# A change to a kernel

A Trainium2 kernel in raw Bass. Each change is traced through the code before it is run; then its result is given, and at the end why.

## The inputs

From the reference program:

~~~python
kernel_name = 'mk_gnn_resnorm_d4_gnn_r8_4f521a'
~~~

The reference program's inputs, by name, type and shape:

~~~text
x: float32 [12500, 64]
src: int32 [200000]
dst: int32 [200000]
edge_attr_16: float32 [200000, 16]
edge_attr_64: float32 [200000, 64]
L0_gnn_W_edge: float32 [16, 1]
L0_gnn_b_edge: float32 [1]
L0_gnn_W_node: float32 [64, 64]
L0_gnn_b_node: float32 [64]
L1_gnn_W_filter: float32 [64, 192]
L1_gnn_b_filter: float32 [64]
L1_gnn_gamma_filter: float32 [64]
L1_gnn_beta_filter: float32 [64]
L1_gnn_W_core: float32 [64, 192]
L1_gnn_b_core: float32 [64]
L1_gnn_gamma_core: float32 [64]
L1_gnn_beta_core: float32 [64]
L2_gnn_W: float32 [64, 64]
L2_gnn_a: float32 [128]
L3_gnn_W1: float32 [64, 64]
L3_gnn_b1: float32 [64]
L3_gnn_W2: float32 [64, 64]
L3_gnn_b2: float32 [64]
~~~

## The kernel

This version passes the check below. Parts that the changes do not touch are left out, as marked.

~~~python
from collections import namedtuple
from contextlib import ExitStack
import concourse.bass as bass
from concourse import mybir
ALU = mybir.AluOpType
ACT = mybir.ActivationFunctionType
AX = mybir.AxisListType
F32 = mybir.dt.float32
BF16 = mybir.dt.bfloat16
I32 = mybir.dt.int32
P = 128
N = 12500
E = 200000
D = 64
K16 = 16
W = -(-N // P)
# ... lines 17 to 24 left out
G = 8
PAIR = 2 * G
S = -(-(T + W - 1) // P) * P
SB = S // P
ITER = S // PAIR
SPAD = S + 2 * PAIR
CHUNKS_S = 4
CH = S // CHUNKS_S
# ... lines 33 to 41 left out
D1 = D + 1
# ... lines 43 to 48 left out
def build(nc, x, src, dst, ea16, ea64, w_edge, b_edge, w_node, b_node,
          w_filter, b_filter, gamma_f, beta_f, w_core, b_core, gamma_c, beta_c,
          w_att, a_att, w1, b1, w2, b2, out):
    with ExitStack() as ctx:
# ... lines 53 to 62 left out
        y_stash = dram("y_stash", (2 * ITER, P, G * 2 * D))
        h_stash = dram("h_stash", (2 * ITER, P, G * D2))
        x_n = sb("x_n", [P, W, D])
        acc_w = sb("acc_w", [P, W + G, D1])
        acc = acc_w[:, 0:W, :]
        tab = sb("tab", [P, W, 2 * D])
        aux = sb("aux", [P, W, D1])
# ... lines 70 to 74 left out
        win_s, row_s, rel_s, rel2_s = (place_s[k * 32:k * 32 + 1, :] for k in range(4))
        buf_a = sb("buf_a", [P, 2, G, 2 * D])
        buf_b = sb("buf_b", [P, 2, G, 2 * D])
        buf_c = sb("buf_c", [P, 2, G, 2 * D])
        buf_d = sb("buf_d", [P, 2, G, 2 * D])
# ... lines 80 to 93 left out
        ident = sb("ident", [P, P])
# ... lines 95 to 112 left out
        bn_col = sb("bn_col", [P, 8])
        bn = sb("bn", [P, 2, 2 * D])
# ... lines 115 to 117 left out
        ot_b = buf_d[:, 0, :, :].rearrange("p u f -> p (u f)").bitcast(BF16).rearrange("p (b u f) -> p b u f", b=2, u=G)
        def split_rows(buf, k):
            return buf[:, k, :, :].rearrange("p u f -> p (u f)").bitcast(BF16)[:, 0:G * D3].rearrange("p (u f) -> p u f", f=D3)
        g_rows = [split_rows(buf_b, k) for k in range(2)] + [split_rows(buf_c, k) for k in range(2)]
        g_hot = buf_a[:, 0, :, :].rearrange("p u f -> p (u f)").bitcast(BF16).rearrange("p (b u f) -> p b u f", b=2, u=G)
        g_sum = [buf_d[:, k, :, 0:D] for k in range(2)]
        att_ring = aux_flat[:, 2 * G * P:2 * G * P + RING * G * D2].rearrange("p (q u f) -> p q u f", q=RING, u=G)
        att_rows = [att_ring[:, q, :, :] for q in range(RING)]
        sq = aux_flat[:, G * P:3 * G * P].rearrange("p (b u f) -> p b u f", b=2, u=G)
        ea_s = aux_flat[:, 3 * G * P:5 * G * P].rearrange("p (q u f) -> p q u f", q=4, u=G)
        acc_flat = acc_w[:, :, :].rearrange("p a b -> p (a b)")
        stat = acc_flat[:, 0:2 * G * P].rearrange("p (k u f) -> p k u f", k=2, u=G)
        yv = acc_flat[:, 2 * G * P:4 * G * P].rearrange("p (b u f) -> p b u f", b=2, u=G)
# ... lines 131 to 140 stand in the diff
        l2b_hot, l2b_rows = [buf_a, hot2], [buf_c, buf_b]
        xt_at, xs_at = W * D1 - 2 * WPC * P, W * D1 - 2 * WPC * P - 2 * WPC * D
# ... lines 143 to 148 stand in the diff
        def regions(bank, n):
            return ps[:, bank:bank + 2, :].rearrange("p c (k f) -> p (c k) f", f=P)[:, :, 0:n]
        def by_bank(ap):
            return ap.rearrange("p (k c) f -> p c k f", c=2)
        src_t = buf_a[:, :, :, :].rearrange("p a b c -> p (a b) c")[:, 0:TB, :].bitcast(I32)
        dst_t = buf_b[:, :, :, :].rearrange("p a b c -> p (a b) c")[:, 0:TB, :].bitcast(I32)
        src_f = buf_c[:, :, :, :].rearrange("p a b c -> p (a b) c")[:, 0:TB, :]
        dst_f = buf_d[:, :, :, :].rearrange("p a b c -> p (a b) c")[:, 0:TB, :]
# ... lines 157 to 170 left out
        stage = buf_a[:, :, :, :].rearrange("p a b c -> p (a b) c")
        NAMES = [
            "passed",
# ... lines 174 to 252 left out
            "edges_in1",
            "edges_in2",
            "edges_in3",
            "y_stored0",
            "y_stored1",
# ... lines 258 to 279 stand in the diff
            "l2_scores",
            "l2_max",
            "l2_bank_free",
            "l2_max_kept",
            "h_stored0",
# ... lines 285 to 330 left out
        y_in = [s.l1b_y_in0, s.l1b_y_in1, s.l1b_y_in2, s.l1b_y_in3]
# ... lines 332 to 338 left out
        def bc(ap, shape):
            return ap.to_broadcast(shape)
        def step_slice(t, g):
            return t[:, bass.ds(g * G, G)]
        def step_col(t, g, u):
            return t[:, bass.ds(g * G + u, 1)]
        def load8(engine, table, g, top):
            _, v = nc.values_load_multi_w_load_instructions(
                table[:, bass.ds(g * G, G)], engines=(engine,), min_val=0, max_val=top,
                skip_runtime_bounds_check_because="the table's entries are clamped to it")
            return v
        def load1(engine, table, g, top):
            _, v = nc.values_load_multi_w_load_instructions(
                table[:, bass.ds(g * G, 1)], engines=(engine,), min_val=0, max_val=top,
                skip_runtime_bounds_check_because="the table's entries are clamped to it")
            return v[0]
        def one_hot(engine, to, g):
            return engine.tensor_tensor(to, bc(iota[:, :].unsqueeze(1), [P, G, P]),
                                        bc(step_slice(dst_s, g).unsqueeze(2), [P, G, P]), ALU.is_equal)
        def window(t, w, n, start=0):
            return t[:, bass.ds(w, 1), start:start + n].rearrange("p a b -> p (a b)")
        def blocks_of(c):
            first, last = max(c * CH - (W - 1), 0), c * CH + CH - 1
# ... lines 362 to 368 left out
        def _(sp):
# ... lines 370 to 402 left out
            for k, (gam, half) in enumerate(((gamma_c, 0), (gamma_f, 1), (beta_c, 0), (beta_f, 1))):
                sp.dma_start(bn_col[half * D:half * D + D, 2 + k // 2:3 + k // 2], gam.rearrange("(d a) -> d a", a=1)).then_inc(s.bias_loaded, 16)
# ... lines 405 to 416 left out
            tab_l = tab_flat[:, 0:W * D1].rearrange("p (w f) -> p w f", f=D1)
# ... lines 418 to 421 left out
            def store_tab(table, n, base):
                with sp.Fori(0, CHUNKS // 2) as i:
                    for k in range(2):
                        c = i * 2 + k
                        sp.wait_ge(s.stage_full, c + (base + 1))
                        sp.dma_start(table.rearrange("(p w) f -> p w f", p=P)[:, bass.ds(c * WPC, WPC), :],
# ... lines 428 to 432 left out
            def load_edges(g, q):
                starts = load8(mybir.EngineType.SP, row_s, g, E - P)
                for u in range(G):
                    sp.dma_start(ea_s[:, q, u, :], ea64[bass.ds(starts[u], P), :]).then_inc(e_in[q], 16)
            def l1_pair(i, half, first):
                for b in range(2):
                    g = i * 2 + b
                    sp.wait_ge(s.l1_transposed, g + 1)
                    sp.sem_inc(s.passed, 1)
                    load_edges(g + 4, 2 * half + b)
                if not first:
# ... lines 444 to 446 left out
                for b in range(2):
                    g = i * 2 + b
                    sp.wait_ge(s.l1_made, g + 1)
                    sp.dma_start(y_stash[bass.ds(g, 1), :, :].rearrange("a p f -> (a p) f"),
                                 buf_c[:, b, :, :].rearrange("p u f -> p (u f)")).then_inc(y_out[b], 16)
# ... lines 452 to 455 left out
            with sp.Fori(1, ITER // 2) as i:
                for half in range(2):
                    l1_pair(i * 2 + half, half, False)
            for b in range(2):
                sp.wait_ge(y_out[b], ITER * 16)
# ... lines 461 to 472 stand in the diff
                    g = i * RING + q
                    rows_landed(sp, i, q, 1)
                    sp.dma_start(h_stash[bass.ds(g, 1), :, :].rearrange("a p f -> (a p) f"),
                                 att_rows[q].rearrange("p u f -> p (u f)")).then_inc(h_stored[q], 16)
                    sp.wait_ge(h_stored[q], i * 16 + 16)
                    sp.sem_inc(s.passed, 1)
                    sp.wait_ge(s.l2_scores, g + 1)
                    sp.sem_inc(s.l2_rows_used, 1)
            with sp.Fori(0, ITER // 2) as i:
                for q in range(4):
                    g = i * 4 + q
                    sp.wait_ge(s.l2b_rows_used, g + 1)
                    sp.dma_start(l2b_h[q // 2][:, q % 2, :, :].rearrange("p u f -> p (u f)"),
                                 h_stash[bass.ds(g, 1), :, :].rearrange("a p f -> (a p) f")).then_inc(h_in[q], 16)
# ... lines 487 to 498 left out
        def _(pool):
# ... lines 500 to 506 left out
            runs = SROWS * D1 // P // ZEROS
            for k in range(LANES):
                pool.dma_start(lane_tab[k].rearrange("(p r) f -> p (r f)", p=P).rearrange("p (a z) -> p a z", z=ZEROS),
                               bc(zeros[:, :].unsqueeze(1), [P, runs, ZEROS])).then_inc(fill[k], 16)
            with pool.Fori(0, ITER) as i:
                for b in range(2):
                    g = i * 2 + b
                    pool.wait_ge(s.l0_sums_copied, g + 3)
                    pool.sem_inc(s.passed, 1)
                    for u in range(G):
                        k = u % LANES
                        pool.wait_ge(fill[k], i * 64 + (16 + 32 * b + 16 * (u // LANES)))
                        pool.sem_inc(s.l0_landed if u == LANES - 1 else s.passed, 1)
                        pool.indirect_dma_start(lane_tab[k][:, :], bass.IndirectOffsetOnAxis(ap=idx[:, b, u:u + 1], axis=0),
                                                rows[:, b, u, 0:D1], None, compute_op=ALU.add).then_inc(fill[k], 16)
# ... lines 522 to 524 left out
            def gathers(table, to, idx_ready, free):
                with pool.Fori(0, TURNS) as i:
                    for q in range(RING):
                        pool.wait_ge(idx_ready, i * RING + (q + 1))
                        pool.sem_inc(s.passed, 1)
                        pool.wait_ge(free, i * RING + (q + 1))
                        pool.sem_inc(s.passed, 1)
                        for u in range(G):
                            pool.indirect_dma_start(to[q][:, u, :], None, table[:, :],
# ... lines 534 to 552 stand in the diff
            gathers(gcn_tab[0], g_rows, s.g0_indices, s.g0_rows_used)
            pool.wait_ge(s.gcn_stored, 64)
            gathers(gcn_tab[1], g_rows, s.g1_indices, s.g1_rows_used)
        @block.scalar
        def _(act):
            act.wait_ge(s.weights_loaded, 16 * 9)
            act.wait_ge(s.gate_lin, 1)
            act.activation(gate_t, gate_t, ACT.Sigmoid, bias=be_c[:, 0:1]).then_inc(s.gate_done, 1)
            act.wait_ge(s.wt_made, 1)
            act.activation(wt[:, 0:TE], ps[:, 6, 0:TE], ACT.Copy).then_inc(s.wt_copied, 1)
            for h in range(2):
                act.activation(wte[h * D:h * D + D, h, :], ps[h * D:h * D + D, 6, TE:TE + 2 * D], ACT.Copy).then_inc(s.wt_copied, 1)
            act.activation(wt[0:D, TA:TA + D], wsm[0:D, WA:WA + D], ACT.Copy).then_inc(s.wt_copied, 1)
            act.activation(xt[1][0:D, 0:D], ps[0:D, 7, 0:D], ACT.Copy).then_inc(s.wt_copied, 1)
            act.wait_ge(s.wa_made, 1)
            act.activation(wt[0:D, TA + D:TA + D2], ps[0:D, 7, D:D2], ACT.Copy).then_inc(s.wt_copied, 1)
            def node_copies(base, view):
                def x_copy(c, k):
                    act.activation(xs[k], view[:, bass.ds(c * WPC, WPC), :], ACT.Copy).then_inc(s.node_xs, 1)
                def xt_copy(c, k):
                    act.wait_ge(s.node_xt, c + (base + 1))
                    act.wait_ge(s.node_products, c + (base + 1))
                    act.activation(xt[k], ps[0:D, 2 * k:2 * k + 2, :].rearrange("p a b -> p (a b)")[:, 0:WPC * P],
# ... lines 576 to 578 left out
                with act.Fori(0, CHUNKS // 2 - 1) as i:
# ... lines 580 to 586 left out
            def l0_gates_copy(g, b):
                act.wait_ge(s.l0_gates, g + 1)
                act.activation(buf_d[:, b, :, :], regions(2 * b, P), ACT.Copy).then_inc(s.l0_gates_copied, 1)
            def l0_rows_copy(g, b):
# ... lines 591 to 594 left out
                act.activation(rows[:, b, :, 0:D1], regions(4 + 2 * b, D1), ACT.Copy).then_inc(s.l0_sums_copied, 1)
            l0_gates_copy(0, 0)
            with act.Fori(0, ITER - 1) as i:
# ... lines 598 to 610 left out
            def next_indices(i, q, ready, conv):
                rows_landed(act, i, q, conv)
                act.activation(idx[:, q, :], src_s[:, bass.ds(i * (RING * G) + (RING * G + q * G), G)], ACT.Copy).then_inc(ready, 1)
# ... lines 614 to 617 left out
            def l1_copies(g, b):
                act.wait_ge(s.l1_transposed, g + 1)
                act.activation(buf_d[:, b, :, :].rearrange("p u f -> p (u f)"), ps[:, b, :].bitcast(BF16), ACT.Copy)
                act.activation(buf_a[:, b, 0:4, :].rearrange("p u f -> p (u f)"), ps[:, 2 + b, :], ACT.Copy).then_inc(s.l1_trans_copied, 1)
            for b in range(2):
                l1_copies(b, b)
            with act.Fori(0, TURNS) as i:
# ... lines 625 to 628 left out
                        q = 2 * half + b
                        next_indices(i, q, s.l1_indices, 0)
                        act.wait_ge(s.l1_masked, i * RING + (q + 1))
                        act.wait_ge(s.l1_sq_added, i * RING + (q + 1))
                        act.activation(sq[:, b, :, :], yv[:, b, :, :], ACT.Square).then_inc(s.l1_squared, 1)
# ... lines 634 to 648 stand in the diff
            act.wait_ge(s.l1_indices, RING * (TURNS + 1))
            indices(s.l2_indices)
            with act.Fori(0, TURNS) as i:
                for q in range(RING):
                    next_indices(i, q, s.l2_indices, 1)
            def l2b_copies(i, half):
                for b in range(2):
                    act.wait_ge(s.l2b_transposed, i * 2 + (b + 1))
                    act.activation(ot_b[:, b, :, :].rearrange("p u f -> p (u f)"), ps[:, b, :].bitcast(BF16), ACT.Copy).then_inc(s.l2b_trans_copied, 1)
# ... lines 658 to 662 left out
            def l2b_turn(i, half, later):
                act.wait_ge(s.l2b_args, i + 1)
                act.activation(ex[:, :, :], tmp_c[:, 2:4, :], ACT.Exp).then_inc(s.l2b_weights, 1)
# ... lines 666 to 671 left out
            with act.Fori(0, ITER // 2 - 1) as i:
# ... lines 673 to 675 left out
            act.activation(ex[:, :, :], tmp_c[:, 2:4, :], ACT.Exp).then_inc(s.l2b_weights, 1)
            act.wait_ge(s.elu_in, 1)
            act.activation(scratch, scratch, ACT.Exp).then_inc(s.elu_out, 1)
# ... lines 679 to 689 left out
            with act.Fori(0, TURNS) as i:
# ... lines 691 to 697 left out
            with act.Fori(0, TURNS) as i:
# ... lines 699 to 704 left out
        def _(pe):
            pe.wait_ge(s.consts_made, 1)
            pe.wait_ge(s.key_ready, 1)
            for b in range(TB):
                last = pe.matmul(region(b, P), bc(key[:, b:b + 1], [P, P]), ident[:, :], start=True, stop=True)
            last.then_inc(s.key_rows, 1)
            pe.wait_ge(s.weights_loaded, 16 * 9)
            i64 = ident[0:D, 0:D]
            wps = ps[:, 6, :]
# ... lines 714 to 719 left out
            pe.matmul(ps[0:D, 7, 0:D], wsm[0:D, WA:WA + D], i64, start=True, stop=True).then_inc(s.wt_made, 1)
            pe.wait_ge(s.wt_copied, 5)
            pe.matmul(ps[0:D, 7, D:D2], xt[1][0:D, 0:D], a2[:, :], start=True, stop=True).then_inc(s.wa_made, 1)
# ... lines 723 to 764 left out
            def l0_rows(g, b):
                pe.wait_ge(s.l0_sources, g + 1)
                pe.wait_ge(s.l0_gates_copied, g + 1)
                for u in range(G):
                    last = pe.matmul(region(8 * b + u, P), bc(srcg[:, b, u:u + 1], [P, P]), ident[:, :], start=True, stop=True)
                last.then_inc(s.l0_source_rows, 1)
            def l0_gates(g, b):
                pe.wait_ge(s.l0_gated_hot, g + 1)
                pe.wait_ge(s.l0_same, g + 1)
                for u in range(G):
                    last = pe.matmul(region(8 * b + u, P), buf_a[:, b, u, :], buf_b[:, b, u, :], start=True, stop=True)
                last.then_inc(s.l0_gates, 1)
            def l0_sums(g, b):
                ws = load8(mybir.EngineType.PE, win_s, g, W - 1)
                pe.wait_ge(s.l0_gates_copied, g + 3)
                pe.wait_ge(s.l0_sums_copied, g + 1)
                for u in range(G):
                    o = 16 + 8 * b + u
                    pe.matmul(region(o, D1)[:, D:D1], buf_b[:, b, u, :], step_col(valid_s, g, u), start=True, stop=True)
                    last = pe.matmul(region(o, D), buf_d[:, b, u, :], window(tab, ws[u], D), start=True, stop=True)
# ... lines 785 to 792 left out
            with pe.Fori(0, ITER - 1) as i:
# ... lines 794 to 800 left out
            def l1_transposes(turn, q, g):
                b = q % 2
                pe.wait_ge(e_in[q], turn * (G * 16) + G * 16)
                pe.wait_ge(s.l1_hot, g + 1)
                ob_ps = ps[:, b, :].bitcast(BF16)
                for u in range(G):
                    pe.transpose(ob_ps[:, u * P:u * P + P], ob[:, b, u, :], ident_b[:, :])
                for u in range(G // 2):
                    last = pe.transpose(ps[:, 2 + b, u * P:u * P + P],
                                        ea_s[:, q, 2 * u:2 * u + 2, :].rearrange("p a f -> p (a f)"), ident[:, :])
# ... lines 811 to 813 left out
            def l1_products(g, b):
                ws = load8(mybir.EngineType.PE, win_s, g, W - 1)
                pe.wait_ge(s.l1_trans_copied, g + 1)
                pe.wait_ge(s.l1_bank_free, g + 1)
                for u in range(G):
                    o = region(16 + 8 * b + 4 * (u % 2) + u // 2, P)
                    pe.matmul(o, buf_d[:, b, u, :], window(tab, ws[u], P), start=True, stop=False)
                    last = pe.matmul(o, buf_a[:, b, u // 2, :], wte[:, u % 2, :], start=False, stop=True)
                last.then_inc(s.l1_products, 1)
            with pe.Fori(0, ITER // 2) as i:
                for half in range(2):
                    for b in range(2):
                        l1_products(i * 4 + (2 * half + b), b)
                        l1_transposes(i + half, 2 * (1 - half) + b, i * 4 + (2 * half + b + 2))
            pe.wait_ge(s.l1_sq_added, 2 * ITER + 2)
            for k in range(2):
# ... lines 830 to 839 stand in the diff
                              bc(ident_b[:, 0:n].unsqueeze(1), [P, 4, n]), start=True, stop=False, skip_group_check=True)
                rel = load8(mybir.EngineType.PE, rel_s, g, (G - 1) * P)
                for u in range(G):
                    last = pe.matmul(ps_flat[:, bass.ds(rel[u] + bank * 512, n)], left[:, u, :], right[:, u, 0:n],
                                     start=False, stop=True, skip_group_check=True)
                return last
            def aggregate(left_ready, conv, free, done):
                with pe.Fori(0, TURNS) as i:
                    for q in range(RING):
# ... lines 849 to 852 left out
                        for c in range(4):
                            pe.matmul(ps[:, 4 * (q % 2) + c, :].rearrange("p (k f) -> p k f", f=P), zero_b[:, :],
                                      bc(ident_b[:, :].unsqueeze(1), [P, 4, P]), start=True, stop=False, skip_group_check=True)
                        rel = load8(mybir.EngineType.PE, rel2_s, g, (G - 1) * 2 * P)
                        for u in range(G):
# ... lines 858 to 870 stand in the diff
                for q in range(RING):
                    b = q % 2
                    g = i * RING + q
                    rows_landed(pe, i, q, 1)
                    pe.wait_ge(s.l2_not_hot, g + 1)
                    pe.wait_ge(s.l2_bank_free, g + 1)
                    for u in range(G):
                        pe.matmul(region(8 * b + u, P), buf_a[:, b, u, :], ident[:, :], start=True, stop=False)
                        last = pe.matmul(region(8 * b + u, P), bc(att_rows[q][:, u, D1:D2], [P, P]), ident[:, :], start=False, stop=True)
                    last.then_inc(s.l2_scores, 1)
            pe.wait_ge(s.max_done, 1)
            def l2b_transposes(g, q):
                pe.wait_ge(s.l2b_hot, g + 1)
                for u in range(G):
                    last = pe.transpose(ps[:, q % 2, :].bitcast(BF16)[:, u * P:u * P + P], ob4[:, q, u, :], ident_b[:, :])
                last.then_inc(s.l2b_transposed, 1)
            def l2b_targets(g, b):
                ws = load8(mybir.EngineType.PE, win_s, g, W - 1)
                pe.wait_ge(s.l2b_trans_copied, g + 1)
                for u in range(G):
                    last = pe.matmul(ps[:, 2, 6 * (b * G + u):6 * (b * G + u) + 6], ot_b[:, b, u, :], window(sums_b, ws[u], 6), start=True, stop=True)
                last.then_inc(s.l2b_targets, 1)
            def l2b_sums(g, half, b):
# ... lines 894 to 896 left out
                add_group(l2b_hot[half][:, b, :, :], l2b_rows[half][:, b, :, :], g, 4 + 2 * b, D1).then_inc(s.l2b_sums, 1)
# ... lines 898 to 908 left out
            with pe.Fori(0, ITER // 2 - 1) as i:
# ... lines 910 to 921 left out
        def _(dve):
            count = [0]
            def link(ins):
                count[0] += 1
                ins.then_inc(s.dve_done, 1)
                dve.wait_ge(s.dve_done, count[0])
# ... lines 928 to 931 left out
            link(dve.tensor_scalar(ident[:, :], iota[:, :], ids[:, 0:1], None, ALU.is_equal))
            link(dve.tensor_copy(ident_b[:, :], ident[:, :]))
            link(dve.tensor_scalar(below[:, :], iota[:, :], ids[:, 0:1], None, ALU.is_lt))
            link(dve.tensor_scalar(trash[:, :], ids[:, 0:1], float(TRASH), None, ALU.add))
# ... lines 936 to 956 left out
            dve.tensor_tensor(key[:, :], key[:, :], ids[:, :], ALU.add).then_inc(s.key_ready, 1)
# ... lines 958 to 998 left out
            for c in range(CHUNKS_S):
# ... lines 1000 to 1006 left out
                dve.tensor_copy(gate_s[:, at], ps[:, 2, 0:CH]).then_inc(s.steps_made, 1)
# ... lines 1008 to 1024 left out
            def to_tab0(c, k):
                for k0, k1 in ((0, 4), (4, 7)):
                    last = dve.tensor_tensor(tab[:, bass.ds(c * WPC + k0, k1 - k0), 0:D], products(4, k0, k1, k)[:, :, 0:D],
# ... lines 1028 to 1035 left out
            with dve.Fori(0, ITER) as i:
                for b in range(2):
# ... lines 1038 to 1059 left out
                    dve.tensor_tensor(idxf[:, b, :], tmp_c[:, b, :], srcg[:, b, :], ALU.add).then_inc(s.l0_rows_known, 1)
                    dve.wait_ge(s.l0_rows_known, g + 1)
                    assert k == KL0
            def norm(t, n, ready=None):
# ... lines 1064 to 1068 left out
                dve.tensor_scalar(col_a[:, :], col_a[:, :], 1.0 / D, EPS, ALU.mult, ALU.add).then_inc(s.norm_var, 1)
# ... lines 1070 to 1073 left out
                else:
                    for start, end in OUT_PARTS:
                        dve.tensor_tensor(x_n[:, start:end, :], t[:, start:end, :],
                                          bc(col_b[:, start:end].unsqueeze(2), [P, end - start, D]), ALU.mult).then_inc(ready, 1)
# ... lines 1078 to 1090 left out
            link(dve.tensor_tensor(sums_d, sums_d, bc(col_b[:, :].unsqueeze(2), [P, W, D]), ALU.mult))
            link(dve.tensor_tensor(sums_d, sums_d, x_n[:, :, :], ALU.add))
# ... lines 1093 to 1095 left out
            def to_src_tab(c, k):
                dve.wait_ge(s.stage_free, c + 1)
                for k0 in range(0, WPC, 2):
# ... lines 1099 to 1101 left out
                    last = dve.tensor_tensor(tab[:, bass.ds(c * WPC + k0, k1 - k0), :], pr[:, :, 2 * D:4 * D],
                                             bc(bias_d[:, :].unsqueeze(1), [P, k1 - k0, 2 * D]), ALU.add)
# ... lines 1104 to 1115 left out
            for b in range(2):
                one_hot(dve, ob[:, b, :, :], b).then_inc(s.l1_hot, 1)
            def l1_sums(i, half):
                for b in range(2):
                    g = i * RING + (2 * half + b)
                    dve.wait_ge(s.l1_transposed, g + 1)
                    one_hot(dve, ob[:, b, :, :], g + 2).then_inc(s.l1_hot, 1)
                for b in range(2):
# ... lines 1124 to 1128 left out
                    dve.tensor_tensor(by_bank(buf_c[:, b, :, :]), ps[:, 4 + 2 * b:6 + 2 * b, :].rearrange("p c (k f) -> p c k f", f=P),
                                      by_bank(l1_rows[q]), ALU.add).then_inc(s.l1_made, 1)
# ... lines 1131 to 1134 left out
                    dve.tensor_tensor(yv[:, b, :, :], buf_c[:, b, :, :], bc(step_slice(valid_s, g).unsqueeze(2), [P, G, P]),
                                      ALU.mult).then_inc(s.l1_masked, 1)
                    dve.wait_ge(s.l1_masked, g + 1)
                    dve.wait_ge(s.l1_added, g + 1)
                    dve.tensor_tensor(stat[:, 0, :, :], stat[:, 0, :, :], yv[:, b, :, :], ALU.add).then_inc(s.l1_added, 1)
                for b in range(2):
# ... lines 1141 to 1143 left out
                    dve.tensor_tensor(stat[:, 1, :, :], stat[:, 1, :, :], sq[:, b, :, :], ALU.add).then_inc(s.l1_sq_added, 1)
            with dve.Fori(0, TURNS) as i:
# ... lines 1146 to 1149 left out
            scale, shift, gam, bet, mean, var, std = (bn_col[:, k:k + 1] for k in (0, 1, 2, 3, 5, 6, 7))
            link(dve.tensor_scalar(mean, ps[:, 4, 0:1], 1.0 / E, None, ALU.mult))
            link(dve.tensor_scalar(var, ps[:, 5, 0:1], 1.0 / E, None, ALU.mult))
            link(dve.tensor_tensor(scale, mean, mean, ALU.mult))
            link(dve.tensor_tensor(var, var, scale, ALU.subtract))
            dve.tensor_scalar(var, var, 0.0, EPS, ALU.max, ALU.add).then_inc(s.bn_var, 1)
            dve.wait_ge(s.bn_made, 1)
# ... lines 1157 to 1214 stand in the diff
            dve.sem_inc(s.node_in, 1)
            link(dve.memset(stage[:, 0:2 * WPC, D:D1], 1.0))
            def to_att_tab(c, k):
                dve.wait_ge(s.stage_free, c + (CHUNKS + 1))
                for k0, k1 in ((0, 4), (4, 7)):
# ... lines 1220 to 1222 left out
                    last_stage = dve.tensor_copy(to[:, :, D1:D2], pr[:, :, D:D1])
                    last = dve.tensor_copy(sums[:, bass.ds(c * WPC + k0, k1 - k0), 0:1], pr[:, :, D1:D2])
# ... lines 1225 to 1231 left out
            with dve.Fori(0, ITER) as i:
                for b in range(2):
                    g = i * 2 + b
                    for u in range(G):
                        last = dve.tensor_scalar(buf_a[:, b, u, :], iota[:, :], step_col(dst_s, g, u), -BIG, ALU.not_equal, ALU.mult)
                    last.then_inc(s.l2_not_hot, 1)
                for b in range(2):
                    g = i * 2 + b
                    ws = load8(mybir.EngineType.DVE, win_s, g, W - 1)
# ... lines 1241 to 1244 left out
                    for u in range(G):
                        m = mx[:, bass.ds(ws[u], 1)]
# ... lines 1247 to 1250 left out
            link(dve.tensor_tensor(col_a[:, :], mx[:, :], sc, ALU.add))
            link(dve.scalar_tensor_tensor(mxc, col_a[:, :], 0.2, col_a[:, :], ALU.mult, ALU.max))
            rest = col_b[:, :]
            for k, v in enumerate((sc, mxc)):
                for part in range(3):
                    v_b = sums_b[:, :, 2 * part + k:2 * part + k + 1].rearrange("p w a -> p (w a)")
                    link(dve.tensor_copy(v_b, v if part == 0 else rest))
                    if part < 2:
                        link(dve.tensor_tensor(rest, v if part == 0 else rest, v_b, ALU.subtract))
# ... lines 1260 to 1265 left out
            def l2b_scores(i, half, turn):
# ... lines 1267 to 1272 left out
                per_edge = ps[:, 2, 0:6 * PAIR].rearrange("p (v q k) -> p v k q", k=2, q=3)
# ... lines 1274 to 1276 left out
                chain(dve.tensor_reduce(st, per_edge, AX.X, ALU.add))
                for b in range(2):
                    dve.wait_ge(h_in[2 * half + b], turn * 16 + 16)
                chain(dve.tensor_tensor(score, l2b_h[half][:, :, :, D1:D2].rearrange("p b u a -> p (b u a)"),
                                        st[:, :, 0:1].rearrange("p v a -> p (v a)"), ALU.add))
# ... lines 1282 to 1285 left out
            def l2b_add(g, b):
                w0 = load1(mybir.EngineType.DVE, win_s, g, W - 1)
# ... lines 1288 to 1291 left out
            def l2b_pair(i, half, turn, first, last):
                l2b_scores(i, half, turn)
                if not last:
                    if not first:
                        dve.wait_ge(s.l2b_hot_copied, i * 2)
                    for b in range(2):
                        one_hot(dve, ob4[:, 2 * (1 - half) + b, :, :], i * 2 + (b + 2)).then_inc(s.l2b_hot, 1)
# ... lines 1299 to 1301 left out
                for b in range(2):
                    dve.tensor_tensor(l2b_rows[half][:, b, :, 0:D1], l2b_h[half][:, b, :, 0:D1],
                                      bc(ex[:, b, :].unsqueeze(2), [P, G, D1]), ALU.mult).then_inc(s.l2b_weighted, 1)
# ... lines 1305 to 1309 left out
            for b in range(2):
                one_hot(dve, ob4[:, b, :, :], b).then_inc(s.l2b_hot, 1)
# ... lines 1312 to 1332 left out
            def split(conv, scaled):
                for start, end in OUT_PARTS:
                    scaled(rest_d[:, start:end, :], start, end).then_inc(s.split_rest, 1)
                for part in range(2):
                    for h, (start, end) in enumerate(OUT_PARTS):
# ... lines 1338 to 1340 left out
                        dve.tensor_tensor(rest, rest, tab_b[:, start:end, part, :], ALU.subtract).then_inc(s.split_rest, 1)
            split(0, lambda to, start, end: dve.tensor_tensor(to, x_n[:, start:end, :], dinv_bc[:, start:end, :], ALU.mult))
            def to_acc(c, k, conv):
                for k0, k1 in ((0, 4), (4, 7)):
                    last = dve.tensor_tensor(acc[:, bass.ds(c * WPC + k0, k1 - k0), 0:D], products(4, k0, k1, k)[:, :, 0:D],
# ... lines 1346 to 1349 left out
            def gcn(conv, o, outs, accfree, gfree, order):
# ... lines 1351 to 1354 left out
                with dve.Fori(0, ITER) as i:
                    for b in range(2):
                        g = i * 2 + b
                        dve.wait_ge(outs, g + 1)
                        one_hot(dve, g_hot[:, b, :, :], g).then_inc(o, 1)
                    for b in range(2):
                        g = i * 2 + b
                        w0 = load1(mybir.EngineType.DVE, win_s, g, W - 1)
# ... lines 1363 to 1365 left out
                        dve.tensor_reduce(g_sum[b], parts(4 * b), AX.X, ALU.add).then_inc(s.split_joined, 1)
# ... lines 1367 to 1369 left out
                        dve.tensor_tensor(a, a, g_sum[b], ALU.add).then_inc(order, 1)
# ... lines 1371 to 1404 left out
~~~

## The check

Each version is built for the chip and then run in the instruction-level simulator with its race detector on. The run must end, and the outputs must be finite and agree with the reference within bounds. A version can fail by a data race, a semaphore race, a deadlock, NaN or inf, wrong values, a read of memory that it has not written, or a refusal by the build. The simulator fills memory that was never written with NaN and refuses most reads of bytes that still belong to an earlier tile.

## Change 1, to the kernel above

~~~diff
--- before.py
+++ after.py
@@ -131,10 +131,13 @@
         more_rows = acc_flat[:, 4 * G * P:6 * G * P].rearrange("p (b u f) -> p b u f", b=2, u=G)
         l1_rows = [buf_b[:, k, :, :] for k in range(2)] + [more_rows[:, k, :, :] for k in range(2)]
         y_buf = tab[:, 0:4 * G, :].rearrange("p (q u) f -> p q u f", q=4)
-        z_buf = tab[:, 4 * G:8 * G, :].rearrange("p (q u) f -> p q u f", q=4)
+        z_buf = tab[:, 4 * G:8 * G, :].rearrange("p (q u) f -> p q (u f)", q=4)
+        log_buf = buf_b[:, :, :, :].rearrange("p b u f -> p b (u f)")
         tab_flat = tab[:, :, :].rearrange("p a b -> p (a b)")
         hot2 = tab[:, 8 * G:10 * G, :].rearrange("p (b u) f -> p b u f", b=2)
-        lb_hot, lb_rows = [buf_a, hot2], [buf_c, buf_d]
+        lb_hot = [buf_a[:, 0, :, :], buf_a[:, 1, :, :], hot2[:, 0, :, :], hot2[:, 1, :, :]]
+        lb_rows = [buf_c[:, k, :, 0:D1] for k in range(2)]
+        lb_gate = [buf_d[:, k, :, 0:D] for k in range(2)]
         h2 = tab_flat[:, 10 * G * 2 * D:10 * G * 2 * D + 2 * G * D2].rearrange("p (b u f) -> p b u f", b=2, u=G)
         ob4 = aux_flat[:, 0:2 * G * P].bitcast(BF16).rearrange("p (q u f) -> p q u f", q=4, u=G)
         l2b_h = [rows, h2]
@@ -143,6 +146,7 @@
         xs = [aux_flat[:, xs_at + k * WPC * D:xs_at + (k + 1) * WPC * D].rearrange("p (w f) -> p w f", f=D) for k in range(2)]
         xt = [aux_flat[0:D, xt_at + k * WPC * P:xt_at + (k + 1) * WPC * P] for k in range(2)]
         ps = ctx.enter_context(nc.psum_tensor("ps", [P, 8, 512], F32))
+        lb_both = ps[:, 4:6, :].rearrange("p c (v f) -> p (c v) f", f=P)
         def region(k, n):
             return ps[:, k // 4, (k % 4) * P:(k % 4) * P + n]
         ps_flat = ps[:, :, :].rearrange("p a b -> p (a b)")
@@ -258,22 +262,21 @@
             "stat_done",
             "bn_var",
             "bn_made",
-            "bn_spread",
             "bn_ready",
             "l1b_y_in0",
             "l1b_y_in1",
             "l1b_y_in2",
             "l1b_y_in3",
-            "l1b_y_used",
+            "l1b_turned",
             "l1b_normed",
-            "l1b_clamped",
+            "l1b_abs",
             "l1b_act",
             "l1b_softplus",
             "l1b_hot",
+            "l1b_gated",
+            "l1b_back",
             "l1b_messages",
-            "l1b_slot_free",
             "l1b_sums",
-            "l1b_bank_free",
             "l1b_added",
             "l2_indices",
             "l2_not_hot",
@@ -461,12 +464,17 @@
             sp.sem_inc(s.l1_stored, 2)
             for q in range(4):
                 sp.wait_ge(e_in[q], (ITER // 2 + 1) * G * 16)
-            with sp.Fori(0, ITER // 2) as i:
+            def load_y(g, q):
+                sp.dma_start(y_buf[:, q, :, :].rearrange("p u f -> p (u f)"),
+                             y_stash[bass.ds(g, 1), :, :].rearrange("a p f -> (a p) f")).then_inc(y_in[q], 16)
+            sp.wait_ge(s.bn_ready, 1)
+            for q in range(4):
+                load_y(q, q)
+            with sp.Fori(0, ITER // 2 - 1) as i:
                 for q in range(4):
                     g = i * 4 + q
-                    sp.wait_ge(s.l1b_y_used, g + 1)
-                    sp.dma_start(y_buf[:, q, :, :].rearrange("p u f -> p (u f)"),
-                                 y_stash[bass.ds(g, 1), :, :].rearrange("a p f -> (a p) f")).then_inc(y_in[q], 16)
+                    sp.wait_ge(s.l1b_turned, g + 1)
+                    load_y(g + 4, q)
             store_tab(att_tab, D2, CHUNKS)
             with sp.Fori(0, TURNS) as i:
                 for q in range(RING):
@@ -534,19 +542,6 @@
                                                     bass.IndirectOffsetOnAxis(ap=idx[:, q, u:u + 1], axis=0)).then_inc(rows_in[q], 16)
             pool.wait_ge(s.tab_stored, CHUNKS * 16)
             gathers(src_tab, l1_rows, s.l1_indices, s.l1_rows_used)
-            pool.wait_ge(s.bn_ready, 1)
-            pool.sem_inc(s.l1b_y_used, 4)
-            with pool.Fori(0, ITER // 2) as i:
-                for q in range(4):
-                    g = i * 4 + q
-                    z = z_buf[:, q, :, :]
-                    pool.wait_ge(y_in[q], i * 16 + 16)
-                    pool.sem_inc(s.passed, 1)
-                    pool.wait_ge(s.l1b_slot_free, g + 1)
-                    pool.tensor_tensor(z, y_buf[:, q, :, :], bc(bn[:, 0:1, :], [P, G, 2 * D]), ALU.mult).then_inc(s.l1b_normed, 1)
-                    pool.wait_ge(s.l1b_normed, g * 2 + 1)
-                    pool.sem_inc(s.l1b_y_used, 1)
-                    pool.tensor_tensor(z, z, bc(bn[:, 1:2, :], [P, G, 2 * D]), ALU.add).then_inc(s.l1b_normed, 1)
             pool.wait_ge(s.tab_stored, 2 * CHUNKS * 16)
             gathers(att_tab, att_rows, s.l2_indices, s.l2_rows_used)
             pool.wait_ge(s.gcn_stored, 32)
@@ -634,15 +629,26 @@
             act.wait_ge(s.bn_var, 1)
             act.activation(bn_col[:, 7:8], bn_col[:, 6:7], ACT.Sqrt).then_inc(s.bn_made, 1)
             act.preload_act_table_set("natural_log_exp_and_others")
-            with act.Fori(0, ITER) as i:
-                for b in range(2):
-                    m = buf_b[:, b, :, :]
-                    act.wait_ge(s.l1b_clamped, i * 2 + b + 1)
-                    act.activation(m, m, ACT.Exp).then_inc(s.l1b_act, 1)
-                    act.wait_ge(s.l1b_act, i * 6 + (3 * b + 1))
-                    act.activation(m, m, ACT.Ln, bias=1.0).then_inc(s.l1b_act, 1)
-                    act.wait_ge(s.l1b_act, i * 6 + (3 * b + 2))
-                    act.activation(m[:, :, D:2 * D], m[:, :, D:2 * D], ACT.Exp, scale=-1.0).then_inc(s.l1b_act, 1)
+            def lb_logs(t, k, age):
+                if age < 2 * ITER:
+                    a = log_buf[:, k % 2, :]
+                    act.wait_ge(s.l1b_turned, t + 1)
+                    if age >= 2:
+                        act.wait_ge(s.l1b_softplus, t - 1)
+                    act.activation(a, ps_flat[:, (k % 2) * 1024:(k % 2) * 1024 + 1024], ACT.Abs, bias=bn_col[:, 1:2], scale=bn_col[:, 0:1]).then_inc(s.l1b_abs, 1)
+                    act.wait_ge(s.l1b_abs, t + 1)
+                    act.activation(a, a, ACT.Exp, scale=-1.0).then_inc(s.l1b_act, 1)
+                    act.wait_ge(s.l1b_act, t * 2 + 1)
+                    act.activation(a, a, ACT.Ln, bias=1.0).then_inc(s.l1b_act, 1)
+                if 1 <= age <= 2 * ITER:
+                    act.wait_ge(s.l1b_back, t)
+                    act.activation(lb_gate[(k - 1) % 2], lb_both[:, :, D:2 * D], ACT.Exp, scale=-1.0).then_inc(s.l1b_gated, 1)
+            for k in range(4):
+                lb_logs(k, k, k)
+            with act.Fori(1, ITER // 2) as i:
+                for k in range(4):
+                    lb_logs(i * 4 + k, k, 4)
+            lb_logs(2 * ITER, 0, 2 * ITER)
             std(2)
             act.wait_ge(s.node_in, 5)
             node_copies(2 * CHUNKS, x_n)
@@ -830,10 +836,7 @@
                 for u in range(G):
                     last = pe.matmul(ps[:, 4 + k, 0:1], stat[:, k, u, :], ones[:, 0:1], start=(u == 0), stop=(u == G - 1))
             last.then_inc(s.stat_done, 1)
-            pe.wait_ge(s.bn_made, 2)
-            for k in range(2):
-                last = pe.matmul(ps[:, 6, 2 * D * k:2 * D * k + 2 * D], bc(bn_col[:, k:k + 1], [P, P]), ident[:, :], start=True, stop=True)
-            last.then_inc(s.bn_spread, 1)
+            pe.wait_ge(s.bn_ready, 1)
             def add_group(left, right, g, bank, n):
                 for c in range(2):
                     pe.matmul(ps[:, bank + c, :].rearrange("p (k f) -> p k f", f=P)[:, :, 0:n], zero_b[:, :],
@@ -858,13 +861,43 @@
                             last = pe.matmul(ps_flat[:, bass.ds(rel[u] + 4 * (q % 2) * 512, D3)], g_hot[:, q % 2, u, :], g_rows[q][:, u, :],
                                              start=False, stop=True, skip_group_check=True)
                         last.then_inc(done, 1)
-            with pe.Fori(0, ITER // 2) as i:
-                for q in range(4):
-                    g = i * 4 + q
-                    pe.wait_ge(s.l1b_hot, g + 1)
-                    pe.wait_ge(s.l1b_messages, g + 1)
-                    pe.wait_ge(s.l1b_bank_free, g + 1)
-                    add_group(lb_hot[q // 2][:, q % 2, :, :], lb_rows[q // 2][:, q % 2, :, :], g, 2 * q, D1).then_inc(s.l1b_sums, 1)
+            def lb_turn(g, q, turn, age):
+                pe.wait_ge(y_in[q], turn * 16 + 16)
+                if age >= 2:
+                    pe.wait_ge(s.l1b_normed, g - 1)
+                    pe.wait_ge(s.l1b_abs, g - 1)
+                for u in range(G):
+                    last = pe.transpose(ps[:, 2 * (q % 2) + u // 4, (u % 4) * P:(u % 4) * P + P], y_buf[:, q, u, :], ident[:, :])
+                last.then_inc(s.l1b_turned, 1)
+            def lb_sums(g, q):
+                pe.wait_ge(s.l1b_hot, g + 1)
+                pe.wait_ge(s.l1b_messages, g + 1)
+                pe.wait_ge(s.l1b_added, g + 1)
+                add_group(lb_hot[q], lb_rows[q % 2], g, 6, D1).then_inc(s.l1b_sums, 1)
+            def lb_back(g, q, age):
+                pe.wait_ge(s.l1b_softplus, g + 1)
+                if age >= 1:
+                    pe.wait_ge(s.l1b_messages, g)
+                for u in range(G):
+                    last = pe.transpose(ps[:, 4 + u // 4, (u % 4) * P:(u % 4) * P + P], z_buf[:, q, u * P:u * P + P], ident[:, :])
+                last.then_inc(s.l1b_back, 1)
+            def lb_products(t, k, turn, age):
+                if age + 1 < 2 * ITER:
+                    lb_turn(t + 1, (k + 1) % 4, turn + (k + 1) // 4, age + 1)
+                if 2 <= age:
+                    lb_sums(t - 2, (k - 2) % 4)
+                if 1 <= age <= 2 * ITER:
+                    lb_back(t - 1, (k - 1) % 4, age - 1)
+            lb_turn(0, 0, 0, 0)
+            for k in range(4):
+                lb_products(k, k, 0, k)
+            with pe.Fori(1, ITER // 2 - 1) as i:
+                for k in range(4):
+                    lb_products(i * 4 + k, k, i, 4)
+            for k in range(4):
+                lb_products(2 * ITER - 4 + k, k, ITER // 2 - 1, 2 * ITER - 4 + k)
+            for k in range(2):
+                lb_products(2 * ITER + k, k, 0, 2 * ITER + k)
             pe.wait_ge(s.node_in, 5)
             node_product(2 * CHUNKS, wt[0:D, TA:TA + D2], D2, 4)
             with pe.Fori(0, TURNS) as i:
@@ -1157,58 +1190,45 @@
             link(dve.reciprocal(var, std))
             link(dve.tensor_tensor(scale, var, gam, ALU.mult))
             link(dve.tensor_tensor(mean, mean, scale, ALU.mult))
-            dve.tensor_tensor(shift, bet, mean, ALU.subtract).then_inc(s.bn_made, 1)
-            dve.wait_ge(s.bn_spread, 1)
-            link(dve.tensor_copy(bn[:, :, :].rearrange("p a b -> p (a b)"), ps[:, 6, 0:4 * D]))
-            link(dve.tensor_scalar(bn[:, :, D:2 * D], bn[:, :, D:2 * D], -1.0, None, ALU.mult))
+            link(dve.tensor_tensor(shift, bet, mean, ALU.subtract))
+            link(dve.tensor_scalar(bn_col[D:2 * D, 0:2], bn_col[D:2 * D, 0:2], -1.0, None, ALU.mult))
             def add_windows(g, bank, w0, n, order):
                 a = acc_w[:, bass.ds(w0, G), 0:n]
                 dve.wait_ge(order, g + 1)
                 return dve.tensor_tensor(a, a, regions(bank, n), ALU.add).then_inc(order, 1)
             dve.wait_ge(s.l1_stored, 2 * ITER + 2)
-            for half in range(2):
-                link(dve.memset(lb_rows[half][:, :, :, D:D1], 1.0))
+            for k in range(2):
+                link(dve.memset(lb_rows[k][:, :, D:D1], 1.0))
             dve.memset(acc_w[:, :, :], 0.0).then_inc(s.l1b_added, 1)
             dve.sem_inc(s.bn_ready, 1)
-            dve.sem_inc(s.l1b_bank_free, 4)
-            dve.sem_inc(s.l1b_slot_free, 4)
-            def lb_add(g, q):
-                w0 = load1(mybir.EngineType.DVE, win_s, g, W - 1)
-                dve.wait_ge(s.l1b_sums, g + 1)
-                add_windows(g, 2 * q, w0, D1, s.l1b_added)
-                dve.wait_ge(s.l1b_added, g + 2)
-                dve.sem_inc(s.l1b_bank_free, 1)
-            def lb_pair(i, half, first):
-                for b in range(2):
-                    g = i * 2 + b
-                    dve.wait_ge(s.l1b_normed, g * 2 + 2)
-                    dve.wait_ge(s.l1b_slot_free, g + 3)
-                    dve.tensor_scalar(buf_b[:, b, :, :], z_buf[:, 2 * half + b, :, :], 88.0, None, ALU.min).then_inc(s.l1b_clamped, 1)
-                if not first:
-                    for b in range(2):
-                        lb_add(i * 2 + b - 4, 2 * half + b)
-                for b in range(2):
-                    one_hot(dve, lb_hot[half][:, b, :, :], i * 2 + b).then_inc(s.l1b_hot, 1)
-                for b in range(2):
-                    g = i * 2 + b
-                    z = z_buf[:, 2 * half + b, :, 0:D]
-                    dve.wait_ge(s.l1b_act, g * 3 + 3)
-                    dve.tensor_tensor(z, z, buf_b[:, b, :, 0:D], ALU.max).then_inc(s.l1b_softplus, 1)
-                for b in range(2):
-                    g = i * 2 + b
-                    z = z_buf[:, 2 * half + b, :, 0:D]
-                    dve.wait_ge(s.l1b_softplus, g + 1)
-                    dve.tensor_tensor(lb_rows[half][:, b, :, 0:D], z, buf_b[:, b, :, D:2 * D], ALU.mult).then_inc(s.l1b_messages, 1)
-                for b in range(2):
-                    dve.wait_ge(s.l1b_messages, i * 2 + b + 1)
-                    dve.sem_inc(s.l1b_slot_free, 1)
-            for half in range(2):
-                lb_pair(half, half, True)
+            def lb_step(t, k, age):
+                if age < 2 * ITER:
+                    dve.wait_ge(s.l1b_turned, t + 1)
+                    if age >= 4:
+                        dve.wait_ge(s.l1b_back, t - 3)
+                    dve.tensor_scalar(z_buf[:, k, :], ps_flat[:, (k % 2) * 1024:(k % 2) * 1024 + 1024], scale, shift, ALU.mult, ALU.add).then_inc(s.l1b_normed, 1)
+                    if age >= 4:
+                        dve.wait_ge(s.l1b_sums, t - 3)
+                    one_hot(dve, lb_hot[k], t).then_inc(s.l1b_hot, 1)
+                if 1 <= age <= 2 * ITER:
+                    z = z_buf[:, (k - 1) % 4, :]
+                    dve.wait_ge(s.l1b_act, t * 2)
+                    dve.wait_ge(s.l1b_normed, t)
+                    dve.scalar_tensor_tensor(z, z, 0.0, log_buf[:, (k - 1) % 2, :], ALU.max, ALU.add).then_inc(s.l1b_softplus, 1)
+                if age >= 3:
+                    w0 = load1(mybir.EngineType.DVE, win_s, t - 3, W - 1)
+                    dve.wait_ge(s.l1b_sums, t - 2)
+                    add_windows(t - 3, 6, w0, D1, s.l1b_added)
+                if 2 <= age <= 2 * ITER + 1:
+                    dve.wait_ge(s.l1b_gated, t - 1)
+                    dve.tensor_tensor(lb_rows[k % 2][:, :, 0:D], lb_both[:, :, 0:D], lb_gate[k % 2], ALU.mult).then_inc(s.l1b_messages, 1)
+            for k in range(4):
+                lb_step(k, k, k)
             with dve.Fori(1, ITER // 2) as i:
-                for half in range(2):
-                    lb_pair(i * 2 + half, half, False)
-            for q in range(4):
-                lb_add(2 * ITER - 4 + q, q)
+                for k in range(4):
+                    lb_step(i * 4 + k, k, 4)
+            for k in range(3):
+                lb_step(2 * ITER + k, k, 2 * ITER + k)
             link(dve.tensor_copy(deg[:, :], last_d))
             link(dve.scalar_tensor_tensor(sums_d, x_n[:, :, :], 2.0, sums_d, ALU.mult, ALU.add))
             norm(sums_d, 2)
~~~

### Trace

1. Hunks in order.
- Views: `z_buf` becomes [P,4,1024], `log_buf` = `buf_b`, `lb_hot` is four slots, `lb_rows` = `buf_c`, `lb_gate` = `buf_d`.
- `lb_both` = PSUM banks 4-5.
- Semaphores: `bn_spread`, `l1b_y_used`, `l1b_clamped`, `l1b_slot_free` and `l1b_bank_free` go. `l1b_turned`, `l1b_abs`, `l1b_gated` and `l1b_back` come.
- SP: four first loads, then reload after `l1b_turned`.
- Pool: the normalisation loop is removed.
- ACT: `lb_logs` does Abs, Exp, Ln and the gate Exp.
- PE: waits `bn_ready`; `lb_turn` uses banks 0-3, `lb_back` banks 4-5, `lb_sums` banks 6-7.
- DVE: per-partition scale and shift, then `lb_step`.

2. Is the new arithmetic the same? After the forward transpose the partition is the feature, so `scale` and `shift` are `bn_col` columns 0 and 1. Partitions 64-127 are negated under a `link`. The result max(z,0)+ln(1+exp(-|z|)) is softplus(z) for the core half and softplus(-f) for the filter half; `ACT.Exp, scale=-1.0` turns the latter into sigmoid(f). ACT computes func(scale·in+bias), so Abs sees the same z as DVE. The old clamp at 88 is not needed, since exp(-|z|) is at most 1. The values agree.

3. Are operands legal? Forward transpose u goes to bank `2*(q%2)+u//4`, column `(u%4)*P`. `ps_flat[(k%2)*1024:...+1024]` reads exactly those two banks. All PSUM writes are fp32 and come from PE. `scalar_tensor_tensor` has two SBUF inputs, both starting at partition 0. The Trainium skill's ScalarE page lists abs in every table set, so the preloaded set serves Abs, Exp and Ln.

4. Are bytes ready at the first trip? DVE links the `bn_col` writes before `dve.sem_inc(s.bn_ready, 1)`. PE waits `bn_ready`, then increments `l1b_turned`, which ACT waits on before reading `bn_col`. SP waits `bn_ready` before overwriting `tab`, whose PE readers precede `stat_done`. The `sem_inc` does not cover the `acc_w` memset, but `add_windows(0)` waits `l1b_added` >= 1, which that memset gives. `lb_rows` column D is memset and linked.

5. The y slots. SP's prologue loads groups 0-3; trip i reloads g+4 after `l1b_turned` >= g+1. PE had waited for `y_in[q]` at `turn*16+16` before transposing g, so two loads never share an in-flight count. Each slot gets 1+(ITER/2-1)=ITER/2 loads. The last PE turn is group 2·ITER-1, called at age 2·ITER-2 with turn ITER/2-1. Counts agree.

6. Banks 0-3 against rewriting. `lb_turn(g)` waits `l1b_normed` >= g-1 and `l1b_abs` >= g-1, so both readers of group g-2 are finished. At g=2 both need 1. This closes PE against each reader.

7. Log and z buffers. ACT writes `log_buf[t%2]` after `l1b_softplus` >= t-1, which covers t-2. DVE reads group t-1 after `l1b_act` >= 2t. DVE overwrites z slot k after `l1b_back` >= t-3, covering t-4, and the hot slot after `l1b_sums` >= t-3. At t=4 each of these is 1. In-place Exp and Ln are separated by `l1b_act` and `l1b_abs`.

8. Banks 4-5. `lb_back(g)` waits `l1b_softplus` g+1 and `l1b_messages` g. ACT reads after `l1b_back`; DVE reads only after `l1b_gated` >= t-1. Here the two readers are ordered. `lb_gate` slot reuse follows through `lb_back`, which waited for the messages that read it.

9. Banks 6-7. `lb_sums(g)` waits `l1b_added` >= g+1: the memset plus g adds. Row slot reuse at DVE t follows `l1b_sums` >= t-2, which covers t-4. Both are closed.

10. Can the pipeline lock? DVE step t needs turned t+1, act 2t, sums t-2 and gated t-1. PE `lb_products(t-1)` supplies the turn, the sum of t-3 and the back of t-2, and needs only softplus and messages from DVE step t-1. ACT `lb_logs(t-1)` supplies logs t-1 and gate t-2. For t=4: sums >= 2 and gated >= 3 come from PE products(3) and ACT logs(3), which need DVE step 3. No cycle.

11. Last trips. DVE t=2·ITER+2 adds group 2·ITER-1. PE's tail at 2·ITER and 2·ITER+1 sums the last two groups, and the back of 2·ITER-1 falls at 2·ITER. ACT's extra call gates 2·ITER-1. All counts close, so deadlock is out.

12. Are the two readers of banks 0-3 ordered with each other? DVE: `dve.wait_ge(s.l1b_turned, t + 1)`, then `tensor_scalar(z_buf[:, k, :], ps_flat[...])`. ACT: `act.wait_ge(s.l1b_turned, t + 1)`, then Abs on the same `ps_flat` slice. For t=0 both start on banks 0 and 1 from the same increment. ACT's only further wait is `l1b_softplus` >= t-1, which concerns t-2; DVE's are `l1b_back` >= t-3 and older work. No `l1b_normed` wait stands before Abs(t), nor an `l1b_abs` wait before the DVE read. For t=5 the same holds on banks 2 and 3. The Trainium skill's PSUM page says a ScalarE read with a VectorE read on one bank and quadrant collides, with wrong data and an error. Both instructions span all 128 partitions, so every quadrant is shared.

13. Remaining places. Removing the Pool loop drops only Pool's `bn_ready` and y waits; its next gather still waits `tab_stored`. `bn_made` is now waited only at 1, met by ACT's Sqrt. Later node products follow DVE's last add through `node_in`.

14. Weighing. Values, counts and rewriting are closed. The one open place is the simultaneous ACT and DVE read of banks 0-3, first at t=0 and repeated for every group. No bytes change between those reads, so a detector looking only for conflicts with a write would let it through. By the chip's rule it is an unordered bank conflict. The forecast is a PSUM bank conflict reported as a race, with real doubt over whether two reads are counted.

Verdict before the run: it fails with a data race (chance of passing: 46 in 100).

### Result

The version failed with a data race.

~~~text
PsumBankConflict: PSUM bank conflict (core 0): Activation READ(ps) and the earlier DVE READ(ps) both use PSUM bank 0, partitions 0-31, and nothing orders them: the earlier instruction is DVE instruction #4441 and engine Activation is only synchronized with DVE instructions through #4439.
Prior Instruction I-8338 : DVE TensorScalarPtr wait:S[l1b_turned]>=1 out=[dt.float32@tab_set+4096:[[12544, 128], [1, 1024]]] in=[dt.float32@ps_set:[[4096, 128], [1, 1024]], dt.float32@bn_col_set:[[8, 128], [1, 1]], dt.float32@bn_col_set+1:[[8, 128], [1, 1]]] op0=AluOpType.mult reverse0=False op1=AluOpType.add reverse1=False apply_transpose=False is_tensor_scalar_addr=False is_scalar_tensor_tensor=False is_tensor_tensor_scan=False negate_second_output=False  update:S[l1b_normed]++1
Current Instruction I-2075 : ACT Activation wait:S[l1b_turned]>=1 out=[dt.float32@buf_b_set:[[2048, 128], [1, 1024]]] in=[dt.float32@ps_set:[[4096, 128], [1, 1024]], dt.float32@bn_col_set+1:[[8, 128], [1, 1]], dt.float32@bn_col_set:[[8, 128], [1, 1]], 0] func=ActivationFunctionType.Abs  update:S[l1b_abs]++1
~~~

## Trying a fix

Step 12 found it: ACT I-2075's Abs and DVE I-8338 both read bank 0 after `l1b_turned` >= 1; Activation knows DVE only through #4439, not #4441. Abs needs `l1b_normed` >= t+1. Separately, the last add lost its `l1b_added` wait before the likely `acc` reads.

~~~diff
--- before.py
+++ after.py
@@ -634,4 +634,5 @@
                     a = log_buf[:, k % 2, :]
                     act.wait_ge(s.l1b_turned, t + 1)
+                    act.wait_ge(s.l1b_normed, t + 1)
                     if age >= 2:
                         act.wait_ge(s.l1b_softplus, t - 1)
@@ -1230,4 +1231,5 @@
             for k in range(3):
                 lb_step(2 * ITER + k, k, 2 * ITER + k)
+            dve.wait_ge(s.l1b_added, 2 * ITER + 1)
             link(dve.tensor_copy(deg[:, :], last_d))
             link(dve.scalar_tensor_tensor(sums_d, x_n[:, :, :], 2.0, sums_d, ALU.mult, ALU.add))
~~~

DVE's read of group t now ends before Abs(t); `lb_turn` already waits for both before rewriting. DVE reaches norm t needing ACT only through `lb_logs(t-2)`, so no cycle appears. The final wait counts one memset and 2·ITER adds, so it can be met. Banks 4-7 are already ordered. The main doubt is a second fault in left-out lines or at the hand-over to the node products. Chance of passing: 84 in 100.

The patched version passed the check.

The run confirms that no bank conflict or other fault is left for the check; the version was not run on a chip. The patch cures the conflict by putting Abs after DVE's read, giving up only their overlap; the reverse order is another choice. PE's `l1b_normed` wait in `lb_turn` is now implied by its `l1b_abs` wait. The `l1b_added` wait rests on a guess at `last_d`, and no run tested either hunk alone.

## Why change 1 failed

The rule that decides the case is that a ScalarE read and a VectorE read of one bank and quadrant must be ordered. It comes from the message and from the Trainium skill's PSUM page.

Before the change, Pool normalised from `y_buf` into `z_buf`, both in SBUF, and ACT worked on `buf_b`. In that loop DVE alone read PSUM, to add the sums.

A chip meets this fault when the two reads overlap: that page measured a ScalarE read with a VectorE read on one bank and quadrant as an error with mostly wrong data.

The trace in hindsight. The forecast of the failure was right. Step 12 decided it; the result settles step 14's doubt whether two reads count.

Step 10 is false in "needs only softplus and messages from DVE step t-1": `lb_sums(t-3)` also waits `l1b_added` >= t-2, whose last increment is that step's add. The no-cycle result stands.

Step 13 is false in "drops only Pool's `bn_ready` and y waits": `l1b_slot_free` and `l1b_normed` waits went too. Its `node_in` claim rests on left-out lines.

Step 14's "The one open place" missed the removed `dve.wait_ge(s.l1b_added, g + 2)`: in the failing version nothing waits for the last add before `tensor_copy(deg[:, :], last_d)`. The patched version waits for `2 * ITER + 1`. That race is likely, but no run showed it; `last_d` is not printed.

To carry over. When a change lets ScalarE and VectorE both access PSUM, two reads included, check that waits order the two accesses if they share a bank and quadrant, whichever columns they touch; one producer semaphore releasing both does not.
